# Attention side-work scheduling: denominator sum split in two, and auxiliary matmuls limited to every third step

A Trainium2 kernel in Tile, reviewed for correctness before it was run.

## The reference

~~~python
import numpy as np
import jax
import jax.numpy as jnp
def _softmax(x, axis=-1):
    return jax.nn.softmax(x, axis=axis)
def _gelu(x):
    return jax.nn.gelu(x, approximate=True)
def _silu(x):
    return jax.nn.silu(x)
def _sigmoid(x):
    return jax.nn.sigmoid(x)
def _layernorm(x, axis=-1, eps=1e-5):
    m = jnp.mean(x, axis=axis, keepdims=True)
    v = jnp.var(x, axis=axis, keepdims=True)
    return (x - m) / jnp.sqrt(v + eps)
def _scatter_add(tgt, idx, src, axis=0):
    return tgt.at[idx].add(src)
def _segment_sum(src, seg, n):
    return jax.ops.segment_sum(src, seg, n)
kernel_name = 'mk_conv_seq_d2_conv_nchw128_84f03d'
def setup_inputs(seed: int = 0):
    np.random.seed(seed)
    _w = jnp.asarray
    def _rec_inputs():
        import jax
        import jax.numpy as jnp
        _gk = jax.random.key(seed)
        x = -0.0005207 + 1.001 * jax.random.normal(jax.random.fold_in(_gk, 1), (4, 128, 64, 64), jnp.float32)
        return x
    x = _rec_inputs()
    def _L0_conv_setup():
        import jax, jax.numpy as jnp
        import numpy as np
        CHANNELS = 128
        NUM_HEADS = 4
        GROUPS = 8
        EPS = 1e-05
        def _group_norm(x, weight, bias):
            b, c, h, w = x.shape
            xg = x.reshape(b, GROUPS, -1)
            mean = jnp.mean(xg, axis=-1, keepdims=True)
            var = jnp.mean(jnp.square(xg - mean), axis=-1, keepdims=True)
            xn = ((xg - mean) * jax.lax.rsqrt(var + EPS)).reshape(b, c, h, w)
            return xn * weight[None, :, None, None] + bias[None, :, None, None]
        key = jax.random.key(seed)
        ks = jax.random.split(key, 3)
        b, c, h, w = (4, CHANNELS, 64, 64)
        x = jax.random.normal(ks[0], (b, c, h, w), dtype=jnp.float32)
        norm_w = jnp.ones((c,), dtype=jnp.float32)
        norm_b = jnp.zeros((c,), dtype=jnp.float32)
        qkv_w = jax.random.normal(ks[1], (3 * c, c), dtype=jnp.float32) * c ** (-0.5)
        qkv_b = jnp.zeros((3 * c,), dtype=jnp.float32)
        proj_w = jax.random.normal(ks[2], (c, c), dtype=jnp.float32) * c ** (-0.5)
        proj_b = jnp.zeros((c,), dtype=jnp.float32)
        return {'x': x, 'norm_w': norm_w, 'norm_b': norm_b, 'qkv_w': qkv_w, 'qkv_b': qkv_b, 'proj_w': proj_w, 'proj_b': proj_b}
    _L0_conv_all = _L0_conv_setup()
    _L0_conv_in = {k: v for k, v in _L0_conv_all.items() if k in ('norm_w', 'norm_b', 'qkv_w', 'qkv_b', 'proj_w', 'proj_b', )}
    del _L0_conv_all
    def _L1_conv_setup():
        import jax, jax.numpy as jnp
        import numpy as np
        NBITS = 3
        BN_EPS = 1e-05
        def lsq_quantize(w, alpha):
            Qn = -2 ** (NBITS - 1)
            Qp = 2 ** (NBITS - 1) - 1
            g = 1.0 / jnp.sqrt(float(w.size) * Qp)
            alpha_s = alpha * g + jax.lax.stop_gradient(alpha - alpha * g)
            wc = jnp.clip(w / alpha_s, Qn, Qp)
            wq = wc + jax.lax.stop_gradient(jnp.round(wc) - wc)
            return wq * alpha_s
        def conv3x3_decomposed(x, wq):
            B, C, H, W = x.shape
            xp = jnp.pad(x, ((0, 0), (0, 0), (1, 1), (1, 1)))
            out = jnp.zeros((B, wq.shape[0], H, W), dtype=x.dtype)
            for kh in range(3):
                for kw in range(3):
                    out = out + jnp.einsum('bchw,oc->bohw', xp[:, :, kh:kh + H, kw:kw + W], wq[:, :, kh, kw])
            return out
        def batchnorm(x, gamma, beta):
            mean = jnp.mean(x, axis=(0, 2, 3), keepdims=True)
            var = jnp.var(x, axis=(0, 2, 3), keepdims=True)
            xhat = (x - mean) * jax.lax.rsqrt(var + BN_EPS)
            return gamma[None, :, None, None] * xhat + beta[None, :, None, None]
        key = jax.random.key(seed)
        ks = jax.random.split(key, 4)
        B, C, H, W = (32, 128, 56, 56)
        x = jax.random.normal(ks[0], (B, C, H, W), dtype=jnp.float32)
        w1 = jax.random.normal(ks[1], (C, C, 3, 3), dtype=jnp.float32) * 0.05
        w2 = jax.random.normal(ks[2], (C, C, 3, 3), dtype=jnp.float32) * 0.05
        alpha1 = jnp.array([0.02], dtype=jnp.float32)
        alpha2 = jnp.array([0.02], dtype=jnp.float32)
        gamma1 = jnp.ones((C,), dtype=jnp.float32)
        beta1 = jnp.zeros((C,), dtype=jnp.float32)
        gamma2 = jnp.ones((C,), dtype=jnp.float32)
        beta2 = jnp.zeros((C,), dtype=jnp.float32)
        return {'x': x, 'w1': w1, 'alpha1': alpha1, 'gamma1': gamma1, 'beta1': beta1, 'w2': w2, 'alpha2': alpha2, 'gamma2': gamma2, 'beta2': beta2}
    _L1_conv_all = _L1_conv_setup()
    _L1_conv_in = {k: v for k, v in _L1_conv_all.items() if k in ('w1', 'alpha1', 'gamma1', 'beta1', 'w2', 'alpha2', 'gamma2', 'beta2', )}
    del _L1_conv_all
    return {
        "x": x,
        "L0_conv_norm_w": _L0_conv_in["norm_w"],
        "L0_conv_norm_b": _L0_conv_in["norm_b"],
        "L0_conv_qkv_w": _L0_conv_in["qkv_w"],
        "L0_conv_qkv_b": _L0_conv_in["qkv_b"],
        "L0_conv_proj_w": _L0_conv_in["proj_w"],
        "L0_conv_proj_b": _L0_conv_in["proj_b"],
        "L1_conv_w1": _L1_conv_in["w1"],
        "L1_conv_alpha1": _L1_conv_in["alpha1"],
        "L1_conv_gamma1": _L1_conv_in["gamma1"],
        "L1_conv_beta1": _L1_conv_in["beta1"],
        "L1_conv_w2": _L1_conv_in["w2"],
        "L1_conv_alpha2": _L1_conv_in["alpha2"],
        "L1_conv_gamma2": _L1_conv_in["gamma2"],
        "L1_conv_beta2": _L1_conv_in["beta2"],
    }
def reference(x, L0_conv_norm_w, L0_conv_norm_b, L0_conv_qkv_w, L0_conv_qkv_b, L0_conv_proj_w, L0_conv_proj_b, L1_conv_w1, L1_conv_alpha1, L1_conv_gamma1, L1_conv_beta1, L1_conv_w2, L1_conv_alpha2, L1_conv_gamma2, L1_conv_beta2):
    import jax
    import jax.numpy as jnp
    def _L0_conv_ref(x, norm_w, norm_b, qkv_w, qkv_b, proj_w, proj_b):
        import jax, jax.numpy as jnp
        import numpy as np
        CHANNELS = 128
        NUM_HEADS = 4
        GROUPS = 8
        EPS = 1e-05
        def _group_norm(x, weight, bias):
            b, c, h, w = x.shape
            xg = x.reshape(b, GROUPS, -1)
            mean = jnp.mean(xg, axis=-1, keepdims=True)
            var = jnp.mean(jnp.square(xg - mean), axis=-1, keepdims=True)
            xn = ((xg - mean) * jax.lax.rsqrt(var + EPS)).reshape(b, c, h, w)
            return xn * weight[None, :, None, None] + bias[None, :, None, None]
        b, c, h, w = x.shape
        heads = NUM_HEADS
        d = c // heads
        scale = d ** (-0.5)
        x_norm = _group_norm(x, norm_w, norm_b)
        qkv = jnp.einsum('oc,bchw->bohw', qkv_w, x_norm) + qkv_b[None, :, None, None]
        q, k, v = jnp.split(qkv, 3, axis=1)
        def to_heads(t):
            return t.reshape(b, heads, d, h * w).transpose(0, 1, 3, 2)
        q, k, v = (to_heads(q), to_heads(k), to_heads(v))
        attn = jnp.einsum('bhid,bhjd->bhij', q, k) * scale
        attn = jax.nn.softmax(attn, axis=-1)
        out = jnp.einsum('bhij,bhjd->bhid', attn, v)
        out = out.transpose(0, 1, 3, 2).reshape(b, c, h, w)
        out = jnp.einsum('oc,bchw->bohw', proj_w, out) + proj_b[None, :, None, None]
        return x + out
    def _L1_conv_ref(x, w1, alpha1, gamma1, beta1, w2, alpha2, gamma2, beta2):
        import jax, jax.numpy as jnp
        import numpy as np
        NBITS = 3
        BN_EPS = 1e-05
        def lsq_quantize(w, alpha):
            Qn = -2 ** (NBITS - 1)
            Qp = 2 ** (NBITS - 1) - 1
            g = 1.0 / jnp.sqrt(float(w.size) * Qp)
            alpha_s = alpha * g + jax.lax.stop_gradient(alpha - alpha * g)
            wc = jnp.clip(w / alpha_s, Qn, Qp)
            wq = wc + jax.lax.stop_gradient(jnp.round(wc) - wc)
            return wq * alpha_s
        def conv3x3_decomposed(x, wq):
            B, C, H, W = x.shape
            xp = jnp.pad(x, ((0, 0), (0, 0), (1, 1), (1, 1)))
            out = jnp.zeros((B, wq.shape[0], H, W), dtype=x.dtype)
            for kh in range(3):
                for kw in range(3):
                    out = out + jnp.einsum('bchw,oc->bohw', xp[:, :, kh:kh + H, kw:kw + W], wq[:, :, kh, kw])
            return out
        def batchnorm(x, gamma, beta):
            mean = jnp.mean(x, axis=(0, 2, 3), keepdims=True)
            var = jnp.var(x, axis=(0, 2, 3), keepdims=True)
            xhat = (x - mean) * jax.lax.rsqrt(var + BN_EPS)
            return gamma[None, :, None, None] * xhat + beta[None, :, None, None]
        residual = x
        out = conv3x3_decomposed(x, lsq_quantize(w1, alpha1))
        out = jax.nn.relu(batchnorm(out, gamma1, beta1))
        out = conv3x3_decomposed(out, lsq_quantize(w2, alpha2))
        out = batchnorm(out, gamma2, beta2)
        out = jax.nn.relu(out + residual)
        return out
    def _gn(v, G=32, eps=1e-5):
        B_, C_, H_, W_ = v.shape
        g = v.reshape(B_, G, C_ // G, H_, W_)
        m = jnp.mean(g, axis=(2, 3, 4), keepdims=True)
        s = jnp.var(g, axis=(2, 3, 4), keepdims=True)
        return ((g - m) / jnp.sqrt(s + eps)).reshape(v.shape)
    def _ln_c(v, eps=1e-6):
        m = jnp.mean(v, axis=1, keepdims=True)
        s = jnp.var(v, axis=1, keepdims=True)
        return (v - m) / jnp.sqrt(s + eps)
    def _ln_t(v, eps=1e-5):
        m = jnp.mean(v, axis=-1, keepdims=True)
        s = jnp.var(v, axis=-1, keepdims=True)
        return (v - m) / jnp.sqrt(s + eps)
    def _to_tokens(v):
        B_, C_, H_, W_ = v.shape
        return v.reshape(B_, C_, H_ * W_).transpose(0, 2, 1)
    def _from_tokens(t, like):
        B_, C_, H_, W_ = like.shape
        return t.transpose(0, 2, 1).reshape(B_, C_, H_, W_)
    x = _L0_conv_ref(x, L0_conv_norm_w, L0_conv_norm_b, L0_conv_qkv_w, L0_conv_qkv_b, L0_conv_proj_w, L0_conv_proj_b)
    x = _L1_conv_ref(x, L1_conv_w1, L1_conv_alpha1, L1_conv_gamma1, L1_conv_beta1, L1_conv_w2, L1_conv_alpha2, L1_conv_gamma2, L1_conv_beta2)
    return x
~~~

## The kernel before

This version passed the check below.

Parts that the change does not touch are left out, as marked.

~~~python
import math
from contextlib import ExitStack
import concourse.bass as bass
import concourse.tile as tile
from concourse import mybir
from concourse.masks import make_identity
from concourse._compat import with_exitstack
F32 = mybir.dt.float32
AF = mybir.ActivationFunctionType
ALU = mybir.AluOpType
AX = mybir.AxisListType
PSUM = bass.MemoryType.PSUM
P = 128
GROUP = 16
HEADS = 4
D = 32
TAPS = 9
FB = 512
EPS = 1e-5
QN, QP = -4.0, 3.0
SPLIT = 1.5 * 2.0**15
ROUND = 1.5 * 2.0**23
F32R = mybir.dt.float32r
I32 = mybir.dt.int32
LIMIT = 1e12
# ... lines 26 to 45 left out
):
    count = _fast(tc, x, norm_w, norm_b, qkv_wt, qkv_b, proj_wt, proj_b,
                  w1, alpha1, gamma1, beta1, w2, alpha2, gamma2, beta2, out, ctx)
    with tc.If(count > 0):
        _general(tc, x, norm_w, norm_b, qkv_wt, qkv_b, proj_wt, proj_b,
                 w1, alpha1, gamma1, beta1, w2, alpha2, gamma2, beta2, out)
def _fast(tc, x, norm_w, norm_b, qkv_wt, qkv_b, proj_wt, proj_b,
          w1, alpha1, gamma1, beta1, w2, alpha2, gamma2, beta2, out, outer):
    flag = outer.enter_context(tc.tile_pool(name="flag", bufs=1))
    cnt = flag.tile([1, 1], I32, name="cnt")
    with ExitStack() as ctx:
        ctx.enter_context(tc.manual_schedule())
        _fast_body(ctx, tc, x, norm_w, norm_b, qkv_wt, qkv_b, proj_wt, proj_b,
                   w1, alpha1, gamma1, beta1, w2, alpha2, gamma2, beta2, out, cnt)
    return tc.nc.values_load(cnt[0:1, 0:1], min_val=0, max_val=P)
def _fast_body(ctx, tc, x, norm_w, norm_b, qkv_wt, qkv_b, proj_wt, proj_b,
               w1, alpha1, gamma1, beta1, w2, alpha2, gamma2, beta2, out, cnt):
    nc = tc.nc
    B, C, H, W = x.shape
    assert C == P and W == 64
    N = H * W
    RB = FB // W
    NB = N // FB
    NK = N // P
    KB = FB // P
    SCALE = D ** -0.5
    PW = W + 2
    const = ctx.enter_context(tc.tile_pool(name="const", bufs=1))
    small = ctx.enter_context(tc.tile_pool(name="small", bufs=2))
    def column(v, name):
        t = const.tile([P, 1], F32, name=name)
        nc.gpsimd.dma_start(out=t, in_=v.rearrange("(c o) -> c o", o=1))
        return t
    gavg = const.tile([P, P], F32, name="gavg")
    nc.gpsimd.memset(gavg, 1.0 / GROUP)
# ... lines 81 to 85 left out
    mhalf = const.tile([P, 1], F32, name="mhalf")
    nc.gpsimd.memset(mhalf, -0.5)
    ones = const.tile([P, D], F32, name="ones")
    nc.gpsimd.memset(ones, 1.0)
    worst = const.tile([P, FB // D], F32, name="worst")
    nc.gpsimd.memset(worst, 0.0)
    nw, nb = column(norm_w, "nw"), column(norm_b, "nb")
    wqkv = const.tile([P, 3 * P], F32, name="wqkv")
    nc.gpsimd.dma_start(out=wqkv, in_=qkv_wt)
    bkq = const.tile([P, 2], F32, name="bkq")
    nc.gpsimd.dma_start(out=bkq[:, 0:1], in_=qkv_b[P : 2 * P].rearrange("(c o) -> c o", o=1))
    nc.gpsimd.dma_start(out=bkq[:, 1:2], in_=qkv_b[0:P].rearrange("(c o) -> c o", o=1))
    bv = const.tile([P, P], F32, name="bv")
    nc.gpsimd.dma_start(out=bv, in_=qkv_b[2 * P : 3 * P].partition_broadcast(P))
    wp = const.tile([P, P], F32, name="wp")
# ... lines 101 to 104 left out
    def rsqrt_eps(var, name):
        r = small.tile([P, 1], F32, name=name, tag="rs")
        nc.vector.tensor_scalar(r, var, EPS, None, ALU.add)
        nc.gpsimd.tensor_tensor(r, r, mhalf, ALU.pow)
        return r
    wq = [const.tile([P, TAPS, P], F32R, name=f"wq{i}") for i in range(2)]
    alpha_s = []
    gfac = 1.0 / math.sqrt(float(P * P * TAPS) * QP)
    def quant_tasks(pool):
        tasks = []
        for i, (w, alpha) in enumerate(((w1, alpha1), (w2, alpha2))):
            al = const.tile([P, 1], F32, name=f"al{i}")
            nc.gpsimd.dma_start(out=al, in_=alpha.partition_broadcast(P))
            t = {n: const.tile([P, 1], F32, name=f"{n}{i}")
# ... lines 119 to 131 left out
            for c in range(3):
                def taps(i=i, c=c, w=w, t=t):
                    tk, tq = (pool.tile([P, 2, FB], F32, name=f"t{n}{i}{c}", tag=n) for n in "kq")
# ... lines 135 to 137 left out
                    nc.vector.tensor_scalar(q0, wr, t["inv"], -8.0, ALU.mult, ALU.max)
                    nc.vector.tensor_scalar(q0, q0, 8.0, None, ALU.min)
                    nc.vector.tensor_scalar(qh, q0, SPLIT, None, ALU.add)
                    nc.vector.tensor_scalar(qh, qh, SPLIT, None, ALU.subtract)
# ... lines 142 to 146 left out
                    nc.vector.scalar_tensor_tensor(q0, wr, t["ninv"], q0, ALU.mult, ALU.add)
                    nc.vector.tensor_scalar(q0, q0, QN, QP, ALU.max, ALU.min)
                    nc.vector.tensor_scalar(q0, q0, ROUND, None, ALU.add)
                    nc.vector.tensor_scalar(wq[i][:, 3 * c : 3 * c + 3, :], q0, ROUND, None,
                                            ALU.subtract)
                tasks.append(taps)
        return tasks
    dram = ctx.enter_context(tc.tile_pool(name="dram", bufs=1, space=bass.MemoryType.DRAM))
    kpool = ctx.enter_context(tc.tile_pool(name="kpool", bufs=NB + 1))
    pss = ctx.enter_context(tc.tile_pool(name="pss", bufs=3, space=PSUM))
    psa = ctx.enter_context(tc.tile_pool(name="psa", bufs=2, space=PSUM))
    y0 = [dram.tile([P, N], F32, name=f"y0_{b}") for b in range(B)]
    BR = 2 * RB
    KW = (BR + 2) * PW
    att = ExitStack()
    vpool = att.enter_context(tc.tile_pool(name="vpool", bufs=NB + 1))
    qpool = att.enter_context(tc.tile_pool(name="qpool", bufs=2))
    stage = att.enter_context(tc.tile_pool(name="stage", bufs=1))
    xpool = att.enter_context(tc.tile_pool(name="xpool", bufs=3))
    ppool = att.enter_context(tc.tile_pool(name="ppool", bufs=9))
    rpool = att.enter_context(tc.tile_pool(name="rpool", bufs=1))
    wpool = att.enter_context(tc.tile_pool(name="wpool", bufs=1))
    def stack_tile(name):
        return kpool.tile([P, KW], F32R, name=name, tag="k")
    def f32(t):
        return t.bitcast(F32)
    def x_chunk(b, j):
        return x[b].rearrange("c h w -> c (h w)")[:, j * FB : (j + 1) * FB]
    def load_x(b, j):
        t = xpool.tile([P, FB], F32, name=f"x{b}_{j}", tag="x")
        nc.sync.dma_start(out=t, in_=x_chunk(b, j))
        return t
    norm = {}
    def norm_parts(b, st):
        mv = small.tile([P, 2], F32, name=f"mv{b}", tag="mv")
        mean = small.tile([P, 1], F32, name=f"mean{b}", tag="mean")
        dv = small.tile([P, 1], F32, name=f"dv{b}", tag="dv")
        gm = {}
        def one():
            nc.vector.bn_aggr(mv, st.rearrange("p j s -> p (j s)"))
            gm[0] = psa.tile([P, FB], F32, name=f"gm{b}", tag="a")
            nc.tensor.matmul(gm[0][:, 0:1], gavg, mv[:, 0:1], start=True, stop=True)
        def two():
            nc.vector.tensor_copy(mean, gm[0][:, 0:1])
# ... lines 191 to 193 left out
        def three():
            gm[1] = psa.tile([P, FB], F32, name=f"gv{b}", tag="a")
            nc.tensor.matmul(gm[1][:, 0:1], gavg, dv, start=True, stop=True)
        def four():
            r = rsqrt_eps(gm[1][:, 0:1], f"gr{b}")
            a = small.tile([P, 1], F32, name=f"ga{b}", tag="ga")
            nc.vector.tensor_tensor(a, r, nw, ALU.mult)
            c = small.tile([P, 1], F32, name=f"gc{b}", tag="gc")
            nc.vector.tensor_tensor(c, mean, a, ALU.mult)
            nc.vector.tensor_tensor(c, nb, c, ALU.subtract)
            wn = wpool.tile([P, 3 * P], F32, name=f"wn{b}", tag="wn")
            nc.vector.tensor_scalar(wn, wqkv, a, None, ALU.mult)
            cb = wpool.tile([P, P], F32, name=f"cb{b}", tag="cb")
            nc.vector.tensor_copy(cb, c.to_broadcast([P, P]))
            norm[b] = [wn, c, cb]
        def five():
            wn, c, cb = norm[b]
            gm[2] = psa.tile([P, FB], F32, name=f"gb{b}", tag="a")
            nc.tensor.matmul(gm[2][:, 0:1], wqkv[:, P : 2 * P], c, start=True, stop=True)
            nc.tensor.matmul(gm[2][:, 1:2], wqkv[:, 0:P], c, start=True, stop=True)
            nc.tensor.matmul(gm[2][:, P : 2 * P], cb, wqkv[:, 2 * P : 3 * P], start=True, stop=True)
        def six():
            b2 = wpool.tile([P, 2], F32, name=f"b2_{b}", tag="b2")
            nc.vector.tensor_tensor(b2, gm[2][:, 0:2], bkq, ALU.add)
            bvn = wpool.tile([P, P], F32, name=f"bvn{b}", tag="bvn")
            nc.vector.tensor_tensor(bvn, gm[2][:, P : 2 * P], bv, ALU.add)
            norm[b] = norm[b][0], b2, bvn
        return one, two, three, four, five, six
    kd, qd, vd = {}, {}, {}
    qs, ks, vs = {}, {}, {}
    def banded(out, w, x):
        for c in range(HEADS):
            cs = slice(c * D, (c + 1) * D)
            nc.tensor.matmul(out[cs, :], w[:, cs], x, start=True, stop=True)
    def project_parts(b, j, xin, start=False):
        kd[b, j] = dram.tile([2, P, FB], F32, name=f"kd{b}_{j}")
        qd[b, j] = dram.tile([2, P, FB], F32, name=f"qd{b}_{j}")
        vd[b, j] = dram.tile([P, FB], F32, name=f"vd{b}_{j}")
        ps = {}
        def bank(what):
            if start:
                t = pss.tile([P, 2, FB], F32, name=f"p{what}{b}_{j}", tag="s")
                return t[:, 0, :]
            return psa.tile([P, FB], F32, name=f"p{what}{b}_{j}", tag="a")
        def staged(n, what):
            if start:
                t = ppool.tile([P, HEADS, FB], F32, name=f"{what}st{b}_{j}", tag="p")[:, :n, :]
            else:
                t = stage.tile([P, n, FB], F32, name=f"{what}st{b}_{j}", tag=what)
            return t
        def mm(what, o):
            ps[what] = bank(what)
            banded(ps[what], norm[b][0][:, o : o + P], xin())
        def parts(what, o, dst):
            t = staged(2, what)
            bias = norm[b][1][:, o : o + 1]
            hi, lo = (t[:, i, :].bitcast(F32R) for i in range(2))
            nc.scalar.activation(hi, ps[what], AF.Identity, bias=bias)
            nc.vector.scalar_tensor_tensor(lo, ps[what], bias, t[:, 0, :], ALU.add, ALU.subtract)
            nc.sync.dma_start(out=dst[b, j].rearrange("s p n -> p s n"), in_=t)
        def mmv():
# ... lines 255 to 258 left out
        def evac_v():
# ... lines 260 to 263 left out
            nc.sync.dma_start(out=vd[b, j], in_=v)
        return [lambda: mm("k", P), lambda: parts("k", 0, kd),
                lambda: mm("q", 0), lambda: parts("q", 1, qd), mmv, evac_v]
    def load_k(b, j):
# ... lines 268 to 272 left out
    def load_v(b, j):
        v = vs[b, j] = vpool.tile([P, KB, P], F32, name=f"v{b}_{j}", tag="v")
        nc.sync.dma_start(out=v.rearrange("p i f -> p (i f)"), in_=vd[b, j])
    def load_q(b, j):
        q = qs[b, j] = qpool.tile([P, 2, 2, FB], F32R, name=f"q{b}_{j}", tag="q")
# ... lines 278 to 281 left out
    blocks = [(b, qb) for b in range(B) for qb in range(NB)]
    pts, acc, rsum, msum = {}, {}, {}, {}
    MOVED = range(0, NK - 6, 5)
    def scores(pair):
        step, half = divmod(pair, 2)
        n, kt = divmod(step, NK)
        b, qb = blocks[n]
        q, k = qs[b, qb], ks[b, kt // KB]
        c0 = (kt % KB) * P
        if half == 0:
            pts[step] = ppool.tile([P, HEADS, FB], F32, name=f"p{n}_{kt}", tag="p")
        s = pss.tile([P, 2, FB], F32, name=f"s{n}_{kt}_{half}", tag="s")
        for part in range(2):
            for i in range(2):
                r = slice(64 * i, 64 * (i + 1))
                nc.tensor.matmul(s[:, i, :], k[r, half, c0 : c0 + P], q[r, half, part, :],
                                 start=(part == 0), stop=(part == 1))
        nc.scalar.activation(pts[step][:, 2 * half : 2 * half + 2, :], s, AF.Exp, scale=SCALE)
    def weights(step):
        n, kt = divmod(step, NK)
        v = vs[blocks[n][0], kt // KB]
        pt = pts[step]
        if kt == 0:
            acc[n] = psa.tile([P, FB], F32, name=f"acc{n}", tag="a")
        for h in range(HEADS):
            nc.tensor.matmul(acc[n][h * D : (h + 1) * D, :], v[:, kt % KB, h * D : (h + 1) * D],
                             pt[:, h, :], start=(kt == 0), stop=(kt == NK - 1))
        if kt in MOVED:
            if kt == 0:
                msum[n] = rpool.tile([P, HEADS, FB], F32, name=f"rm{n}", tag="rm")
                nc.sync.dma_start(out=msum[n], in_=pt)
            else:
                nc.gpsimd.dma_start(out=msum[n], in_=pt, accum_op=ALU.add)
        elif kt == 2:
            rsum[n] = rpool.tile([P, HEADS, FB], F32, name=f"r{n}", tag="r")
            nc.vector.tensor_tensor(rsum[n], pts[step - 1], pt, ALU.add)
        elif kt > 2:
            nc.vector.tensor_tensor(rsum[n], rsum[n], pt, ALU.add)
    def finish_parts(n):
        b, qb = blocks[n]
        av = rpool.tile([P, FB], F32, name=f"av{n}", tag="av")
        rc = rpool.tile([P, FB], F32, name=f"rc{n}", tag="rc")
        t = {}
        def copy():
            nc.scalar.copy(av, acc[n])
        def total():
            t["l"] = psa.tile([P, FB], F32, name=f"l{n}", tag="a")
            for r in (msum[n], rsum[n]):
                for h in range(HEADS):
                    nc.tensor.matmul(t["l"][h * D : (h + 1) * D, :], ones, r[:, h, :],
                                     start=(r is msum[n]), stop=(r is rsum[n]))
            t["ls"] = stage.tile([P, 1, FB], F32, name=f"ls{n}", tag="v")[:, 0, :]
            nc.scalar.copy(t["ls"], t["l"])
        def spread():
            t["lq"] = rpool.tile([P, FB // D], F32, name=f"lq{n}", tag="lq")
            nc.sync.dma_start(out=t["lq"], in_=t["ls"][0:P:D, :])
        def invert():
            t["rq"] = rpool.tile([P, FB // D], F32, name=f"rq{n}", tag="rq")
            nc.vector.reciprocal(t["rq"], t["lq"])
            t["rd"] = dram.tile([HEADS, FB], F32, name=f"rd{n}")
            nc.sync.dma_start(out=t["rd"].rearrange("h (j c) -> (h j) c", c=FB // D), in_=t["rq"])
            nc.vector.tensor_tensor(worst, worst, t["lq"], ALU.add)
            nc.vector.tensor_tensor(worst, worst, t["rq"], ALU.add)
        def gather():
            for h in range(HEADS):
                nc.sync.dma_start(out=rc[h * D : (h + 1) * D, :],
                                  in_=t["rd"][h].partition_broadcast(D))
        def weigh():
            nc.vector.tensor_tensor(av, av, rc, ALU.mult)
        def residual():
            t["x"] = load_x(b, qb)
        def project():
            t["o"] = psa.tile([P, FB], F32, name=f"po{n}", tag="a")
            banded(t["o"], wp, av)
        def store():
            nc.vector.scalar_tensor_tensor(t["x"], t["o"], bp, t["x"], ALU.add, ALU.add)
            nc.sync.dma_start(out=y0[b][:, qb * FB : (qb + 1) * FB], in_=t["x"])
        return dict(copy=copy, total=total, spread=spread, invert=invert, gather=gather,
                    weigh=weigh, residual=residual, project=project, store=store)
    def band_tile(name):
        return stack_tile(name).rearrange("p (r w) -> p r w", w=PW)
    def border(t, g):
        nc.gpsimd.memset(f32(t)[:, :, 0:1], 0.0)
# ... lines 365 to 368 left out
        if r1 > H:
            nc.gpsimd.memset(f32(t)[:, BR + 1, 1 : 1 + W], 0.0)
        lo, hi = max(r0, 0), min(r1, H)
        return f32(t)[:, lo - r0 : hi - r0, 1 : 1 + W], lo, hi
    def split(t, name):
        hi, lo = band_tile(f"hi{name}"), band_tile(f"lo{name}")
        nc.vector.tensor_copy(hi, f32(t))
        nc.vector.tensor_tensor(lo, f32(t), f32(hi), ALU.subtract)
        return hi, lo
    raw, ready = {}, {}
    def load_band(b, g):
# ... lines 380 to 384 left out
    PRE = 4
    halves = [ppool.tile([P, HEADS, FB], F32, name=f"xh{i}", tag="p") for i in range(2)]
# ... lines 387 to 389 left out
    st = small.tile([P, NB, 6], F32, name="st0", tag="st")
# ... lines 391 to 394 left out
    def first_chunk(j, start):
        return project_parts(0, j, lambda: halves[j // 4][:, j % 4, :], start)
    def load_kv(b, j):
        load_k(b, j)
        load_v(b, j)
    for j in range(PRE):
        for f in first_chunk(j, True):
            f()
        load_k(0, j)
# ... lines 404 to 406 left out
    def schedule(n, before):
        b, qb = blocks[n]
        todo = []
        def add(kt, where, f):
            todo.append((kt, where, f))
        if before:
            add(3, "a", before["total"])
            add(4, "", before["spread"])
            add(6, "", before["invert"])
            add(7, "", before["gather"])
            add(9, "", before["weigh"])
            add(10, "a", before["project"])
            add(11, "", before["store"])
        if n + 1 < len(blocks) and qb < NB - 1:
            add(2, "", lambda: load_q(b, qb + 1))
        if b + 1 < B and qb == NB - 1:
            add(26, "", lambda: load_q(b + 1, 0))
        def chunk(kt, fs, gap, wait):
# ... lines 425 to 427 left out
        if n == 0:
            for j in range(PRE, NB):
                kt = 4 * (j - PRE)
                chunk(kt, first_chunk(j, False), 1, 1)
                add(kt + 1, "", lambda j=j: load_k(0, j))
                add(kt + 3, "", lambda j=j: load_v(0, j))
        if b + 1 < B:
            if qb == 1:
                st = small.tile([P, NB, 6], F32, name=f"st{b + 1}", tag="st")
# ... lines 437 to 440 left out
                        lambda j=j: nc.vector.bn_stats(st[:, j, :], xs[j]))
                for kt, f in zip((25, 26, 27, 28, 29, 30), norm_parts(b + 1, st)):
                    add(kt, "a" if kt % 2 else "", f)
            for j, kt in {2: ((0, 13), (1, 22)), 3: ((2, 13), (3, 22)), 4: ((4, 17),),
                          5: ((5, 17),), 6: ((6, 17),), 7: ((7, 17),)}.get(qb, ()):
                xt = {}
                add(kt - 6, "", lambda j=j, xt=xt: xt.update({0: load_x(b + 1, j)}))
                chunk(kt, project_parts(b + 1, j, lambda xt=xt: xt[0]), 3, 1)
            if qb == NB - 1:
                for j in range(NB - 1):
                    add(4 * j + 1, "", lambda j=j: load_kv(b + 1, j))
        if b > 0 and qb == 0:
            add(1, "", lambda: load_kv(b, NB - 1))
        if b == B - 1 and qb in (1, 2):
            for i, f in enumerate(qtasks[:7] if qb == 1 else qtasks[7:]):
                add(12 + 2 * i, "", f)
        if n == len(blocks) - 1:
# ... lines 458 to 460 left out
            add(24, "", lambda: split_band(0, 1))
        return sorted(todo, key=lambda t: t[0])
    qtasks = quant_tasks(stage)
    steps = len(blocks) * NK
    at = {"pair": 0, "step": 0}
    todo, parts = [], {}
    def side(where, kt):
        while todo and todo[0][0] <= kt and todo[0][1] in (where, ""):
            todo.pop(0)[2]()
    def run_scores(count):
        for _ in range(min(count, 2 * steps - at["pair"])):
            scores(at["pair"])
            at["pair"] += 1
        side("q", at["step"] % NK)
    def run_weights(count):
        for _ in range(min(count, steps - at["step"])):
            n, kt = divmod(at["step"], NK)
            if kt == 0:
                todo[:] = [(-1, w, f) for _, w, f in todo] + schedule(n, parts.get(n - 1))
            weights(at["step"])
            at["step"] += 1
            if kt == NK - 2:
                parts[n] = finish_parts(n)
                parts[n]["residual"]()
            if kt == NK - 1:
                parts[n]["copy"]()
            else:
                side("a", kt)
    run_scores(2)
    while at["step"] < steps:
        for s, w in ((3, 1), (3, 2)):
            run_scores(s)
            run_weights(w)
    for t in todo:
        t[2]()
    bandlist = [(b, g) for b in range(B) for g in range(H // BR)]
    def conv(parts, ps, j, w):
        hi, lo = parts
        n = 0
        for part in (hi, lo):
            for tap in range(TAPS):
                kh, kw = divmod(tap, 3)
                nc.tensor.matmul(ps[:, j, :].rearrange("p (r w) -> p r w", w=W), w[:, tap, :],
                                 part[:, j * RB + kh : j * RB + kh + RB, kw : kw + W],
                                 start=(n == 0), stop=(n == 2 * TAPS - 1))
                n += 1
    def conv_tile(i, b, g):
        return pss.tile([P, 2, FB], F32, name=f"c{i}_{b}_{g}", tag="s")
    early = [conv_tile(0, *bandlist[m]) for m in range(2)]
    last = parts[len(blocks) - 1]
    conv(ready[0, 0, 0], early[0], 0, wq[0])
    last["total"]()
    for what in ("spread", "invert", "gather", "weigh"):
        last[what]()
    conv(ready[0, 0, 0], early[0], 1, wq[0])
    load_band(*bandlist[2])
    conv(ready[0, 0, 1], early[1], 0, wq[0])
    last["project"]()
    last["store"]()
    conv(ready[0, 0, 1], early[1], 1, wq[0])
    split_band(*bandlist[2])
    big = small.tile([P, 1], F32, name="big")
    nc.vector.tensor_reduce(big, worst, AX.X, ALU.max)
    bad = small.tile([P, 1], F32, name="bad")
    nc.vector.tensor_scalar(bad, big, LIMIT, None, ALU.is_gt)
    nbad = psa.tile([P, FB], F32, name="nbad", tag="a")
    nc.tensor.matmul(nbad[0:1, 0:1], bad, ones[:, 0:1], start=True, stop=True)
    nc.vector.tensor_copy(cnt, nbad[0:1, 0:1])
    att.close()
    mid = ctx.enter_context(tc.tile_pool(name="mid", bufs=1))
    cv = [mid.tile([P, N], F32, name=f"cv{b}") for b in range(B)]
    def batch_norm(i, st):
        mv = small.tile([P, 2], F32, name=f"bmv{i}", tag="mv")
        nc.vector.bn_aggr(mv, st.rearrange("p j s -> p (j s)"))
        v = small.tile([P, 1], F32, name=f"bv{i}", tag="dv")
        nc.vector.tensor_scalar(v, mv[:, 1:2], alpha_s[i], alpha_s[i], ALU.mult, ALU.mult)
        r = rsqrt_eps(v, f"br{i}")
        a = small.tile([P, 1], F32, name=f"ba{i}", tag="ga")
        nc.vector.tensor_scalar(a, r, alpha_s[i], bn[i][0], ALU.mult, ALU.mult)
        c = small.tile([P, 1], F32, name=f"bc{i}", tag="gc")
        nc.vector.tensor_tensor(c, mv[:, 0:1], a, ALU.mult)
        nc.vector.tensor_tensor(c, bn[i][1], c, ALU.subtract)
        return a, c
    def layer(i, prepare, done):
        st = mid.tile([P, B * NB, 6], F32, name=f"st{i}")
        for m, (b, g) in enumerate(bandlist):
# ... lines 547 to 551 left out
            for j in range(2):
                c = 2 * g + j
                dst = cv[b][:, c * FB : (c + 1) * FB]
                nc.scalar.copy(dst, ps[:, j, :])
                nc.vector.bn_stats(st[:, b * NB + c, :], dst)
        return batch_norm(i, st)
    def first(m):
        if m + 3 < len(bandlist):
            load_band(*bandlist[m + 3])
        if m + 2 < len(bandlist) and m > 0:
            split_band(*bandlist[m + 2])
    a1, c1 = layer(0, first, early)
    def relu_rows(b, g, t, r0, r1):
        inner, lo, hi = t["inner"]
        a, e = max(r0 + g * BR - 1, lo), min(r1 + g * BR - 1, hi)
        nc.scalar.activation(inner[:, a - lo : e - lo, :],
                             cv[b].rearrange("p (h w) -> p h w", w=W)[:, a:e, :], AF.Relu,
# ... lines 569 to 580 left out
    HN = N // 4
    res = {}
    def load_res(b, i):
        if b < B - 1:
            t = mid.tile([P, HN], F32, name=f"res{b}_{i}")
# ... lines 586 to 624 left out
):
    nc = tc.nc
    B, C, H, W = x.shape
    assert C == P and W == 64
    N = H * W
    RB = FB // W
    NB = N // FB
    NK = N // P
    SCALE = D ** -0.5
    const = ctx.enter_context(tc.tile_pool(name="const", bufs=1))
    small = ctx.enter_context(tc.tile_pool(name="small", bufs=2))
    xp = [const.tile([P, H + 2, W + 2], F32, name=f"xp{b}") for b in range(B)]
    def rows(t, r, n):
        return t[:, 1 + r : 1 + r + n, 1 : 1 + W]
    def zero_border(eng, t):
        eng.memset(t[:, 0, :], 0.0)
# ... lines 641 to 643 left out
    Q = H // 4
# ... lines 645 to 648 left out
    def column(v, name):
        t = const.tile([P, 1], F32, name=name)
        nc.gpsimd.dma_start(out=t, in_=v.rearrange("(c o) -> c o", o=1))
        return t
    ident = const.tile([P, P], F32, name="ident")
    make_identity(nc, ident)
    gavg = const.tile([P, P], F32, name="gavg")
# ... lines 656 to 661 left out
    mhalf = const.tile([P, 1], F32, name="mhalf")
    nc.gpsimd.memset(mhalf, -0.5)
    wqk = const.tile([P, 2, 2, 2, 64], F32, name="wqk")
    nc.gpsimd.memset(wqk, 0.0)
    bqk = const.tile([P, 2, 2], F32, name="bqk")
# ... lines 667 to 681 left out
    wv = const.tile([P, P], F32, name="wv")
    nc.gpsimd.dma_start(out=wv, in_=qkv_wt[:, 2 * P : 3 * P])
    bv = const.tile([P, P], F32, name="bv")
    nc.gpsimd.dma_start(out=bv, in_=qkv_b[2 * P : 3 * P].partition_broadcast(P))
    wp = const.tile([P, P], F32, name="wp")
# ... lines 687 to 692 left out
    def rsqrt_eps(var, name):
        r = small.tile([P, 1], F32, name=name, tag="rs")
        nc.vector.tensor_scalar(r, var, EPS, None, ALU.add)
        nc.gpsimd.tensor_tensor(r, r, mhalf, ALU.pow)
        return r
    wq = [const.tile([P, TAPS, P], F32, name=f"wq{i}") for i in range(2)]
    gfac = 1.0 / math.sqrt(float(P * P * TAPS) * QP)
    with tc.tile_pool(name="quant", bufs=1) as qp:
        for i, (w, alpha) in enumerate(((w1, alpha1), (w2, alpha2))):
            wr = qp.tile([P, TAPS, P], F32, name=f"wr{i}", tag="wr", bufs=2)
            nc.scalar.dma_start(out=wr, in_=w)
            al = small.tile([P, 1], F32, name=f"al{i}")
            nc.gpsimd.dma_start(out=al, in_=alpha.partition_broadcast(P))
            ag = small.tile([P, 1], F32, name=f"ag{i}")
            nc.vector.tensor_scalar(ag, al, gfac, None, ALU.mult)
            a_s = small.tile([P, 1], F32, name=f"a_s{i}")
            nc.vector.tensor_tensor(a_s, al, ag, ALU.subtract)
            nc.vector.tensor_tensor(a_s, ag, a_s, ALU.add)
            a_c = small.tile([P, 1], F32, name=f"a_c{i}")
            nc.vector.tensor_scalar(a_c, a_s, 4097.0, None, ALU.mult)
            a_h = small.tile([P, 1], F32, name=f"a_h{i}")
            nc.vector.tensor_tensor(a_h, a_c, a_s, ALU.subtract)
            nc.vector.tensor_tensor(a_h, a_c, a_h, ALU.subtract)
            a_l = small.tile([P, 1], F32, name=f"a_l{i}")
            nc.vector.tensor_tensor(a_l, a_s, a_h, ALU.subtract)
            inv = small.tile([P, 1], F32, name=f"inv{i}")
            nc.vector.reciprocal(inv, a_s)
            ninv = small.tile([P, 1], F32, name=f"ninv{i}")
            nc.vector.tensor_scalar(ninv, inv, -1.0, None, ALU.mult)
            q0 = qp.tile([P, TAPS, P], F32, name=f"q0{i}", tag="q0")
            nc.vector.tensor_scalar(q0, wr, inv, -8.0, ALU.mult, ALU.max)
            nc.vector.tensor_scalar(q0, q0, 8.0, None, ALU.min)
            qh = qp.tile([P, TAPS, P], F32, name=f"qh{i}", tag="qh")
            nc.vector.tensor_scalar(qh, q0, SPLIT, None, ALU.add)
            nc.vector.tensor_scalar(qh, qh, SPLIT, None, ALU.subtract)
            ql = qp.tile([P, TAPS, P], F32, name=f"ql{i}", tag="ql")
# ... lines 729 to 733 left out
            nc.vector.scalar_tensor_tensor(q0, wr, ninv, q0, ALU.mult, ALU.add)
            nc.vector.tensor_scalar(q0, q0, QN, QP, ALU.max, ALU.min)
            nc.vector.tensor_scalar(q0, q0, ROUND, None, ALU.add)
            nc.vector.tensor_scalar(wq[i], q0, ROUND, a_s, ALU.subtract, ALU.mult)
    with ExitStack() as att:
        big = att.enter_context(tc.tile_pool(name="big", bufs=1))
        pex = att.enter_context(tc.tile_pool(name="pex", bufs=2))
        ps1 = att.enter_context(tc.tile_pool(name="ps1", bufs=1, space=PSUM))
        ps2 = att.enter_context(tc.tile_pool(name="ps2", bufs=2, space=PSUM))
        psa = att.enter_context(tc.tile_pool(name="psa", bufs=2, space=PSUM))
        va = big.tile([P, NK, 2, 3 * D], F32, name="va")
        nc.gpsimd.memset(va[:, :, :, D : 2 * D], 1.0)
        xn, qk = {}, {}
        def group_norm(b):
            st = small.tile([P, NB, 6], F32, name=f"st{b}", tag="st")
            for j in range(NB):
                nc.vector.bn_stats(st[:, j, :], rows(xp[b], j * RB, RB))
            mv = small.tile([P, 2], F32, name=f"mv{b}", tag="mv")
            nc.vector.bn_aggr(mv, st.rearrange("p j s -> p (j s)"))
            gm = psa.tile([P, FB], F32, name=f"gm{b}", tag="acc")
            nc.tensor.matmul(gm[:, 0:1], gavg, mv[:, 0:1], start=True, stop=True)
            mean = small.tile([P, 1], F32, name=f"mean{b}", tag="mean")
            nc.vector.tensor_copy(mean, gm[:, 0:1])
            dv = small.tile([P, 1], F32, name=f"dv{b}", tag="dv")
# ... lines 758 to 760 left out
            gv = psa.tile([P, FB], F32, name=f"gv{b}", tag="acc")
            nc.tensor.matmul(gv[:, 0:1], gavg, dv, start=True, stop=True)
            r = rsqrt_eps(gv[:, 0:1], f"gr{b}")
            a = small.tile([P, 1], F32, name=f"ga{b}", tag="ga")
            nc.vector.tensor_tensor(a, r, nw, ALU.mult)
            c = small.tile([P, 1], F32, name=f"gc{b}", tag="gc")
            nc.vector.tensor_tensor(c, mean, a, ALU.mult)
            nc.vector.tensor_tensor(c, nb, c, ALU.subtract)
            xn[b] = big.tile([P, N], F32, name=f"xn{b}", tag="xn")
# ... lines 770 to 775 left out
        def project_qk(b, pr):
            for t in range(2):
                dst = big.tile([P, N], F32, name=f"qk{t}_{b}_{pr}", tag=f"qk{t}{pr}")
                qk[b, pr, t] = dst
                for j in range(NB // 2):
                    ps = ps2.tile([P, 2, FB], F32, name=f"pqk{b}_{pr}_{t}_{j}", tag="s2")
                    for i in range(2):
                        nc.tensor.matmul(
                            ps[:, i, :],
                            wqk[:, t, pr].rearrange("p h d -> p (h d)"),
                            xn[b][:, (2 * j + i) * FB : (2 * j + i + 1) * FB],
                            start=True, stop=True,
                        )
                    o = dst[:, 2 * j * FB : 2 * (j + 1) * FB]
# ... lines 790 to 794 left out
        def project_v(b):
            for g in range(NK // 4):
                ps = psa.tile([P, 4, P], F32, name=f"pv{b}_{g}", tag="acc")
                for i in range(4):
                    kt = 4 * g + i
                    nc.tensor.matmul(ps[:, i, :], xn[b][:, kt * P : (kt + 1) * P], wv,
                                     start=True, stop=True)
                for h in range(HEADS):
                    c0 = (h % 2) * 2 * D
                    nc.vector.tensor_tensor(
# ... lines 805 to 810 left out
        def max_step(blk, s):
# ... lines 812 to 814 left out
            if s == 0:
                maxima[blk] = small.tile([P, 4, 2], F32, name=f"nmx{b}_{qb}_{pr}", tag="nmx")
            if kb == 0:
                maxima["part"] = small.tile([P, 2, NB], F32, name=f"mx{b}_{qb}_{pr}_{i}", tag="mx")
            mx = maxima["part"]
            ps = ps1.tile([P, 2, FB], F32, name=f"s1_{b}_{qb}_{pr}_{s}", tag="s1")
            c0 = qb * FB + i * P
            for h in range(2):
                nc.tensor.matmul(
                    ps[:, h, :],
                    q[h * 64 : (h + 1) * 64, c0 : c0 + P],
                    k[h * 64 : (h + 1) * 64, kb * FB : (kb + 1) * FB],
                    start=True, stop=True,
                )
            nc.vector.tensor_reduce(mx[:, :, kb], ps, AX.X, ALU.max)
            if kb == NB - 1:
                nc.vector.tensor_reduce(maxima[blk][:, i, :], mx, AX.X, ALU.max, negate=True)
            if s == 4 * NB - 1:
                nmx = maxima.pop(blk)
                pm = psa.tile([P, FB], F32, name=f"pm{b}_{qb}_{pr}", tag="acc")
                for h in range(2):
                    row = slice(h * 64 + D, h * 64 + D + 1)
                    for j in range(4):
                        nc.tensor.matmul(pm[row, j * P : (j + 1) * P], nmx[:, j, h : h + 1], ident,
                                         start=True, stop=True)
                for h in range(2):
                    row = slice(h * 64 + D, h * 64 + D + 1)
                    nc.vector.tensor_copy(q[row, qb * FB : (qb + 1) * FB], pm[row, :])
        def exp_step(blk, kt):
            b, qb, pr = blk
            q, k = qk[b, pr, 0], qk[b, pr, 1]
            ps = ps2.tile([P, 2, FB], F32, name=f"s2_{b}_{qb}_{pr}_{kt}", tag="s2")
            for h in range(2):
                nc.tensor.matmul(
                    ps[:, h, :],
                    k[h * 64 : (h + 1) * 64, kt * P : (kt + 1) * P],
                    q[h * 64 : (h + 1) * 64, qb * FB : (qb + 1) * FB],
                    start=True, stop=True,
                )
            pt = pex.tile([P, 2, FB], F32, name=f"p_{b}_{qb}_{pr}_{kt}", tag="pt")
            nc.scalar.activation(pt, ps, AF.Exp, scale=SCALE)
            return pt
        def av_step(blk, kt, pt, acc):
            for h in range(2):
                nc.tensor.matmul(
                    acc[h * 64 : (h + 1) * 64, :],
                    va[:, kt, blk[2], h * D : h * D + 2 * D],
                    pt[:, h, :],
                    start=(kt == 0), stop=(kt == NK - 1),
                )
        attn = {}
        def finish(blk, acc):
            b, qb, pr = blk
            if pr == 0:
                attn[b, qb] = pex.tile([P, FB], F32, name=f"at{b}_{qb}", tag="at")
            at = attn[b, qb]
            av = pex.tile([P, FB], F32, name=f"av{b}_{qb}_{pr}", tag="av", bufs=1)
            nc.scalar.copy(av, acc)
            rc = pex.tile([P, FB], F32, name=f"rc{b}_{qb}_{pr}", tag="rc", bufs=1)
            def normalize(h, j):
# ... lines 875 to 877 left out
                o = pr * 64 + h * D
                nc.vector.tensor_tensor(at[o : o + D, cs], av[vs, cs], rc[vs, cs], ALU.mult)
            def project():
                ps = psa.tile([P, FB], F32, name=f"po{b}_{qb}", tag="acc")
                nc.tensor.matmul(ps, wp, at, start=True, stop=True)
                xr = rows(xp[b], qb * RB, RB)
                nc.vector.scalar_tensor_tensor(
                    xr, ps.rearrange("p (r w) -> p r w", w=W), bp, xr, ALU.add, ALU.add)
            tasks = [lambda h=h, j=j: normalize(h, j) for h in range(2) for j in range(4)]
            if pr == 1:
                tasks += [lambda: None, project]
            return tasks
        blocks = [(b, qb, pr) for b in range(B) for qb in range(NB) for pr in range(2)]
        group_norm(0)
# ... lines 892 to 897 left out
        for n, blk in enumerate(blocks):
            nxt = blocks[n + 1] if n + 1 < len(blocks) else None
            new = nxt is not None and nxt[0] != blk[0]
            if new:
                group_norm(nxt[0])
                project_qk(nxt[0], 0)
            acc = psa.tile([P, FB], F32, name=f"acc{n}", tag="acc")
# ... lines 905 to 922 left out
    mid = ctx.enter_context(tc.tile_pool(name="mid", bufs=1))
    outs = ctx.enter_context(tc.tile_pool(name="outs", bufs=3))
    psc = ctx.enter_context(tc.tile_pool(name="psc", bufs=6, space=PSUM))
    hp = [mid.tile([P, H + 2, W + 2], F32, name=f"hp{b}") for b in range(B)]
    for b in range(B):
        zero_border(nc.gpsimd, hp[b])
    def conv(b, j, src, w):
        ps = psc.tile([P, RB, W], F32, name="cv", tag="cv")
# ... lines 931 to 935 left out
    def batch_norm(i, st):
        mv = small.tile([P, 2], F32, name=f"bmv{i}", tag="mv")
        nc.vector.bn_aggr(mv, st.rearrange("p j s -> p (j s)"))
        r = rsqrt_eps(mv[:, 1:2], f"br{i}")
        a = small.tile([P, 1], F32, name=f"ba{i}", tag="ga")
        nc.vector.tensor_tensor(a, r, bn[i][0], ALU.mult)
        c = small.tile([P, 1], F32, name=f"bc{i}", tag="gc")
# ... lines 943 to 945 left out
    st = mid.tile([P, B * NB, 6], F32, name="st1")
# ... lines 947 to 957 left out
    st = mid.tile([P, B * NB, 6], F32, name="st2")
# ... lines 959 to 965 left out
    for b in range(B):
        for j in range(4):
            y = outs.tile([P, Q, W], F32, name=f"y{b}_{j}", tag="y")
# ... lines 969 to 972 left out
_INS = ["x", "L0_conv_norm_w", "L0_conv_norm_b", "L0_conv_qkv_w", "L0_conv_qkv_b", "L0_conv_proj_w",
        "L0_conv_proj_b", "L1_conv_w1", "L1_conv_alpha1", "L1_conv_gamma1", "L1_conv_beta1",
        "L1_conv_w2", "L1_conv_alpha2", "L1_conv_gamma2", "L1_conv_beta2"]
_OUTS = [((4, 128, 64, 64), "float32")]
def kernel(**inputs):
# ... lines 978 to 984 left out
    for name in _INS:
# ... lines 986 to 992 left out
        args.append(nc.dram_tensor(f"in_{name}_dram", a.shape, _mybir.dt.from_np(a.dtype), kind="ExternalInput").ap())
    for i, (shape, dtype) in enumerate(_OUTS):
        dt = _mybir.dt.from_np(_np.dtype(dtype))
        args.append(nc.dram_tensor(f"out_{i}_dram", shape, dt, kind="ExternalOutput").ap())
# ... lines 997 to 1002 left out
~~~

## The change

The fast path interleaves side work (softmax denominators, output projection, next-image normalisation and q/k/v projection) with a stream of score and weight matmuls. This version splits the denominator sum into `total1` (the DMA-accumulated part) and `total2` (the VectorE part). It lets at most one matmul-bearing side task run per call of `side`, and only after a single-step `run_weights(1)`, with a denser allowance in block 0. The target steps of the finishing tasks and of the first projection chunks are moved to fit the new slots, so that TensorE gets small, evenly spread extra work.

~~~diff
--- before.py
+++ after.py
@@ -323,14 +323,18 @@
         rc = rpool.tile([P, FB], F32, name=f"rc{n}", tag="rc")
         t = {}
         def copy():
             nc.scalar.copy(av, acc[n])
-        def total():
-            t["l"] = psa.tile([P, FB], F32, name=f"l{n}", tag="a")
-            for r in (msum[n], rsum[n]):
-                for h in range(HEADS):
-                    nc.tensor.matmul(t["l"][h * D : (h + 1) * D, :], ones, r[:, h, :],
-                                     start=(r is msum[n]), stop=(r is rsum[n]))
+        def total(r, first):
+            if first:
+                t["l"] = psa.tile([P, FB], F32, name=f"l{n}", tag="a")
+            for h in range(HEADS):
+                nc.tensor.matmul(t["l"][h * D : (h + 1) * D, :], ones, r[:, h, :],
+                                 start=first, stop=not first)
+        def total1():
+            total(msum[n], True)
+        def total2():
+            total(rsum[n], False)
             t["ls"] = stage.tile([P, 1, FB], F32, name=f"ls{n}", tag="v")[:, 0, :]
             nc.scalar.copy(t["ls"], t["l"])
         def spread():
             t["lq"] = rpool.tile([P, FB // D], F32, name=f"lq{n}", tag="lq")
@@ -355,9 +359,9 @@
             banded(t["o"], wp, av)
         def store():
             nc.vector.scalar_tensor_tensor(t["x"], t["o"], bp, t["x"], ALU.add, ALU.add)
             nc.sync.dma_start(out=y0[b][:, qb * FB : (qb + 1) * FB], in_=t["x"])
-        return dict(copy=copy, total=total, spread=spread, invert=invert, gather=gather,
+        return dict(copy=copy, total1=total1, total2=total2, spread=spread, invert=invert, gather=gather,
                     weigh=weigh, residual=residual, project=project, store=store)
     def band_tile(name):
         return stack_tile(name).rearrange("p (r w) -> p r w", w=PW)
     def border(t, g):
@@ -409,15 +413,16 @@
         todo = []
         def add(kt, where, f):
             todo.append((kt, where, f))
         if before:
-            add(3, "a", before["total"])
-            add(4, "", before["spread"])
-            add(6, "", before["invert"])
-            add(7, "", before["gather"])
-            add(9, "", before["weigh"])
-            add(10, "a", before["project"])
-            add(11, "", before["store"])
+            add(2, "a", before["total1"])
+            add(3, "a", before["total2"])
+            add(6, "", before["spread"])
+            add(8, "", before["invert"])
+            add(9, "", before["gather"])
+            add(11, "", before["weigh"])
+            add(12, "a", before["project"])
+            add(13, "", before["store"])
         if n + 1 < len(blocks) and qb < NB - 1:
             add(2, "", lambda: load_q(b, qb + 1))
         if b + 1 < B and qb == NB - 1:
             add(26, "", lambda: load_q(b + 1, 0))
@@ -440,9 +445,9 @@
                     add(3 * j + 3, "",
                         lambda j=j: nc.vector.bn_stats(st[:, j, :], xs[j]))
                 for kt, f in zip((25, 26, 27, 28, 29, 30), norm_parts(b + 1, st)):
                     add(kt, "a" if kt % 2 else "", f)
-            for j, kt in {2: ((0, 13), (1, 22)), 3: ((2, 13), (3, 22)), 4: ((4, 17),),
+            for j, kt in {2: ((0, 7), (1, 20)), 3: ((2, 7), (3, 20)), 4: ((4, 17),),
                           5: ((5, 17),), 6: ((6, 17),), 7: ((7, 17),)}.get(qb, ()):
                 xt = {}
                 add(kt - 6, "", lambda j=j, xt=xt: xt.update({0: load_x(b + 1, j)}))
                 chunk(kt, project_parts(b + 1, j, lambda xt=xt: xt[0]), 3, 1)
@@ -463,18 +468,20 @@
     qtasks = quant_tasks(stage)
     steps = len(blocks) * NK
     at = {"pair": 0, "step": 0}
     todo, parts = [], {}
-    def side(where, kt):
-        while todo and todo[0][0] <= kt and todo[0][1] in (where, ""):
+    def side(kt, product):
+        while todo and todo[0][0] <= kt and (product or todo[0][1] == ""):
+            where = todo[0][1]
             todo.pop(0)[2]()
+            if where:
+                break
     def run_scores(count):
         for _ in range(min(count, 2 * steps - at["pair"])):
             scores(at["pair"])
             at["pair"] += 1
-        side("q", at["step"] % NK)
     def run_weights(count):
-        for _ in range(min(count, steps - at["step"])):
+        for i in range(min(count, steps - at["step"])):
             n, kt = divmod(at["step"], NK)
             if kt == 0:
                 todo[:] = [(-1, w, f) for _, w, f in todo] + schedule(n, parts.get(n - 1))
             weights(at["step"])
@@ -484,9 +491,9 @@
                 parts[n]["residual"]()
             if kt == NK - 1:
                 parts[n]["copy"]()
             else:
-                side("a", kt)
+                side(kt, count == 1 or (n == 0 and i == 1))
     run_scores(2)
     while at["step"] < steps:
         for s, w in ((3, 1), (3, 2)):
             run_scores(s)
@@ -508,10 +515,10 @@
         return pss.tile([P, 2, FB], F32, name=f"c{i}_{b}_{g}", tag="s")
     early = [conv_tile(0, *bandlist[m]) for m in range(2)]
     last = parts[len(blocks) - 1]
     conv(ready[0, 0, 0], early[0], 0, wq[0])
-    last["total"]()
-    for what in ("spread", "invert", "gather", "weigh"):
+    last["total1"]()
+    for what in ("total2", "spread", "invert", "gather", "weigh"):
         last[what]()
     conv(ready[0, 0, 0], early[0], 1, wq[0])
     load_band(*bandlist[2])
     conv(ready[0, 0, 1], early[1], 0, wq[0])
~~~

## The check

The check is the build for the chip, then a run in the instruction-level simulator with its race detector on. The run must end, and the outputs must be finite and agree with the reference within bounds. The ways it can end:

A. it passes
B. a data race: two accesses to the same memory (SBUF, PSUM or DRAM) that nothing orders, a PSUM bank conflict among them
C. a semaphore race: a wait that different increments can meet, or an increment or clear that is not ordered with a wait and can change what the wait sees
D. deadlock or hang: instructions wait on each other for ever, whether the build finds the cycle, the simulator stops, or the run times out
E. NaN or inf turns up in an output or on the way
F. wrong values: finite, but they differ from the reference by more than the check allows
G. a read of memory that was never written or still holds another tile's data, or an access out of bounds
H. the build refuses the kernel: no space, an operand or instruction that the hardware rules do not allow, or a check of the builder such as low-precision accumulation
I. the chip stops the program with an error

## The review, before the run

**Product slots.** `run_weights` alternates counts 1 and 2, so `count == 1` holds exactly when the global step is a multiple of 3. With NK = 32 that means kt ≡ n (mod 3). At kt = 31 `copy` runs and `side` is not called. Blocks with n≡0 have slots 0, 3, …, 30; n≡1 has 1, 4, …, 28; n≡2 has 2, 5, …, 29. Block 0 has about twice as many.

**Safe points**
- Accumulation in `l`: `start=first` opens each 32-partition quadrant once and `total2` closes it. Other matmuls in between go to other banks. The Trainium skill, "PSUM — Partial Sum Buffer", says a start clears only its own bank and quadrants.
- Block 0: twelve "a" tasks finish by about kt 17. `load_k(0,7)` comes well before the scores of kt 28.
- Two-chunk blocks: 3 + 6 = 9 "a" tasks against 10 or 11 slots.
- At kt 13, `store` sorts before `mmv`, because it was added first. `project` and `mmv` therefore do not overlap in `psa`.
- `xpool`: the residual plus one chunk tile is 2 of 3.
- `load_q(b+1, 0)` at 26 follows `mmv` (23 to 25) and precedes the next block's first scores, issued after kt 29 or 30.
- Tail: `total1` then `total2` run in order, and the convolutions around them use `pss`.

**Slots held across blocks.** `rpool` has `bufs=1`. At kt 0 the `msum[n]` DMA waits for `total1` of n-1. At kt 2 the VectorE add that first writes `rsum[n]` waits for `total2` of n-1 to read `rsum[n-1]`. VectorE, in code order under `manual_schedule`, is therefore stopped from kt 2 until `total2`. Previously that was one step, since `total` ran at kt 3. Now `total2` runs at kt 5, 6 or 7.

With no leftovers this fits `ppool`. At kt 7 TensorE needs `pts` 0 to 7, which is 8 of 9 slots.

**Leftovers from `norm_parts`: the least trusted place.** The parts sit at 25 to 30, with `one`, `three` and `five` marked "a". For n = 1 the slots are …, 25, 28.
- `one` runs at 25 and `two` at 26.
- `three` runs at 28 and `four` at 29.
- `five` finds no slot, so `five` and `six` carry into block 2 with kt = -1.

Block 2 has n≡2, so its first slot is kt 2. `side` runs after `weights`, giving this code order:
1. `weights` at kt 2 emits the `rsum[2]` add on VectorE, which waits for `total2` of block 1.
2. `five` runs and its matmuls write `gm[2]`. `psa` has two slots: `acc[2]` holds one and `gm[2]` takes the other.
3. At kt 3 another VectorE add is emitted, then `six`. Its `nc.vector.tensor_tensor(b2, gm[2][:, 0:2], bkq, ALU.add)` and the `bvn` add are the only readers of `gm[2]`. Both stand behind the stopped add.
4. At kt 5 `total1` asks `psa` for `l`. `acc[2]` lives until kt 31 and `gm[2]` waits for `six`.

The cycle is: the `rsum[2]` add waits for `total2`; `total2` stands behind `total1` on TensorE; `total1` waits for the slot of `gm[2]`; that slot waits for `six`; `six` stands behind the `rsum[2]` add.

Block 9 (slots 27, 30) leaves `four`, `five` and `six`. In block 10 `five` runs at kt 1 and `six` after `weights` of kt 2, so the same cycle forms. Block 17 escapes: `five` runs at kt 0 and `six` at kt 1 of block 18.

The old `side` ran each "a" task at its own kt, so nothing spilled over. The only escape here would be a scheduler that moves `six` ahead of the blocked add, and `manual_schedule` speaks against that. A slot cycle like this is found at build.

No wrong values or unwritten reads are seen. Dependencies and semaphores are generated by the framework.

Chances: A 0.17, B 0.02, C 0.01, D 0.74, E 0.01, F 0.02, G 0.01, H 0.02, I 0.00.

Forecast: D

## The result

The version deadlocked.

~~~text
DeadlockException: Deadlock detected!
Tile rm2_1914 (needed by I-1915, InstDMACopy from kernel.py::312) is waiting for a slot of tag 'rm' of pool 'rpool' (bufs=1); all of that tag's slots are held by rm1_1227.
Tile r2_1944 (needed by I-1945, InstTensorTensor from kernel.py::317) is waiting for a slot of tag 'r' of pool 'rpool' (bufs=1); all of that tag's slots are held by r1_1278.
Tile l1_2010 (needed by I-2011, InstMatmult from kernel.py::331) is waiting for a slot of tag 'a' of pool 'psa' (bufs=2); all of that tag's slots are held by acc2_1909, gb1_1946.
If the tiles on a line above must be live at the same time, raise bufs= for their tag or give some of them another tag.
  line 1004, in kernel: with _tile.TileContext(nc) as tc:
~~~

## The repair

A later version passed the same check. Against the failing version:

~~~diff
--- before.py
+++ after.py
@@ -157,20 +157,21 @@
     psa = ctx.enter_context(tc.tile_pool(name="psa", bufs=2, space=PSUM))
     y0 = [dram.tile([P, N], F32, name=f"y0_{b}") for b in range(B)]
     BR = 2 * RB
     KW = (BR + 2) * PW
     att = ExitStack()
     vpool = att.enter_context(tc.tile_pool(name="vpool", bufs=NB + 1))
     qpool = att.enter_context(tc.tile_pool(name="qpool", bufs=2))
     stage = att.enter_context(tc.tile_pool(name="stage", bufs=1))
     xpool = att.enter_context(tc.tile_pool(name="xpool", bufs=3))
-    ppool = att.enter_context(tc.tile_pool(name="ppool", bufs=9))
+    ppool = att.enter_context(tc.tile_pool(name="ppool", bufs=8))
     rpool = att.enter_context(tc.tile_pool(name="rpool", bufs=1))
+    sums = att.enter_context(tc.tile_pool(name="sums", bufs=2))
     wpool = att.enter_context(tc.tile_pool(name="wpool", bufs=1))
     def stack_tile(name):
         return kpool.tile([P, KW], F32R, name=name, tag="k")
     def f32(t):
         return t.bitcast(F32)
     def x_chunk(b, j):
         return x[b].rearrange("c h w -> c (h w)")[:, j * FB : (j + 1) * FB]
     def load_x(b, j):
         t = xpool.tile([P, FB], F32, name=f"x{b}_{j}", tag="x")
@@ -307,19 +308,19 @@
             nc.tensor.matmul(acc[n][h * D : (h + 1) * D, :], v[:, kt % KB, h * D : (h + 1) * D],
                              pt[:, h, :], start=(kt == 0), stop=(kt == NK - 1))
         if kt in MOVED:
             if kt == 0:
                 msum[n] = rpool.tile([P, HEADS, FB], F32, name=f"rm{n}", tag="rm")
                 nc.sync.dma_start(out=msum[n], in_=pt)
             else:
                 nc.gpsimd.dma_start(out=msum[n], in_=pt, accum_op=ALU.add)
         elif kt == 2:
-            rsum[n] = rpool.tile([P, HEADS, FB], F32, name=f"r{n}", tag="r")
+            rsum[n] = sums.tile([P, HEADS, FB], F32, name=f"r{n}", tag="r")
             nc.vector.tensor_tensor(rsum[n], pts[step - 1], pt, ALU.add)
         elif kt > 2:
             nc.vector.tensor_tensor(rsum[n], rsum[n], pt, ALU.add)
     def finish_parts(n):
         b, qb = blocks[n]
         av = rpool.tile([P, FB], F32, name=f"av{n}", tag="av")
         rc = rpool.tile([P, FB], F32, name=f"rc{n}", tag="rc")
         t = {}
         def copy():
@@ -408,20 +409,20 @@
         if j == 0:
             load_q(0, 0)
         load_v(0, j)
     def schedule(n, before):
         b, qb = blocks[n]
         todo = []
         def add(kt, where, f):
             todo.append((kt, where, f))
         if before:
-            add(2, "a", before["total1"])
-            add(3, "a", before["total2"])
+            add(0, "a", before["total1"])
+            add(2, "a", before["total2"])
             add(6, "", before["spread"])
             add(8, "", before["invert"])
             add(9, "", before["gather"])
             add(11, "", before["weigh"])
             add(12, "a", before["project"])
             add(13, "", before["store"])
         if n + 1 < len(blocks) and qb < NB - 1:
             add(2, "", lambda: load_q(b, qb + 1))
         if b + 1 < B and qb == NB - 1:
~~~

## Which parts matter

Each of these was run through the same check:

- only the part of the repair at lines 166 to 168 (from `ppool = att.enter_context(tc.tile_pool(name="ppool", bufs=9))`) of the failing version: deadlocked, as before
- only the part of the repair at lines 417 to 418 (from `add(2, "a", before["total1"])`) of the failing version: deadlocked, as before
- the repair without its part at lines 316 to 316 (from `rsum[n] = rpool.tile([P, HEADS, FB], F32, name=f"r{n}", tag="r")`) of the failing version: deadlocked, as before
- the repair without its part at lines 417 to 418 (from `add(2, "a", before["total1"])`) of the failing version: passed the check

## Why

**The fault.** The new `side` lets a matmul task run only when `product` is true, and it executes `break` after one such task. Outside block 0, `side(kt, count == 1 or (n == 0 and i == 1))` makes `product` true on every third global step. The `norm_parts` tasks still carry kt 25 to 30, so the slots can run out and leave tasks for the next block. `rsum` and `psa` do not allow for that.

**Block 1.** Its global steps start at 32, so the matmul slots fall at kt 1, 4, …, 25, 28. Step 31 runs `copy` instead of `side`.
- `one` takes kt 25 and `two` runs at 26.
- `three` takes kt 28 and `four` runs at 29.
- `five` finds no slot, so `five` and `six` go to block 2 with kt -1, ahead of its own tasks.

**Block 2.** Its slots fall at kt 2, 5, 8. Counted out in code order:
1. At kt 0, `weights` takes `acc2`, and the first DMA into `rm2` is emitted.
2. At kt 2, `weights` emits the VectorE add that first writes `r2`. Then `side` runs `five`, which writes `gb1`. The message agrees: `r2_1944` precedes `gb1_1946`.
3. At kt 3, another `rsum` add is emitted, then `six`, the only reader of `gb1`.
4. At kt 5, `total1` of block 1 first writes `l1`. `total2` of block 1 is due at kt 8.

**The cycle.**
- The `r2` add, early in VectorE's order, needs the only `r` slot. `r1` holds it until `total2`, which is later.
- `total2` follows `total1` on TensorE, and both use `l1`.
- `l1` needs a `psa` slot, and `acc2` and `gb1` hold both. `acc2` lives to the end of the block.
- `gb1` is released only after `six`, which stands behind the `r2` add on VectorE.

The line about `rm2` is a consequence. It waits for `total1` to read `rm1`, and the cycle closes without it.

The earlier version called `side("a", kt)` after every step but kt 31, so the norm and finishing tasks kept their own kt. `five` ran at 29, `six` at 30 and `total` at 3, so `gb1` never met `l1`.

**The repair.** The effective line is `rsum[n] = sums.tile(...)`, with `sums` declared at `bufs=2`. `r2` can then take the slot that `r0` left, since block 0's `total2` ran back in block 1. VectorE passes the add, `six` reads `gb1`, and `l1` gets its slot. This removes one wait from the cycle, so it is a cure.

The runs decide the rest.
- The pool lines alone still deadlock, because nothing uses `sums` while `rsum` stays in `rpool`.
- The repair without the `rsum` line deadlocks.
- The new times for `total1` and `total2` alone deadlock: `five`, at kt -1, still takes block 2's first slot.
- The repair without those times passes, so they are not needed for the cure.

Lowering `ppool` to 8 balances space. A `p` tile is 4 × 512 × 4 = 8192 bytes per partition, and so is an `r` tile. `sums` adds two of them, while `rpool` and `ppool` give up one each.

**Not settled.** Whether `ppool` had to shrink was not run. The same cycle can be counted for block 10, where `five` lands at kt 1 and `six` after the add of kt 2, but the message names only the first case. Moving the norm tasks earlier so that none spill over was not run.

## On a chip

The build stops here, so no program reaches a chip. If these engine streams were emitted with these waits, VectorE and TensorE would wait for each other for ever: that follows from the cycle in the code, and the Trainium skill's "Debugging Trainium Hangs" lists an unsatisfiable set of waits as a cause of hangs, but no chip run is shown.

## The review in hindsight

The review was right, and the slot waits in its cycle are among those the tool printed: `r2` held up by `r1`, and `l1` held up by `acc2` and `gb1`. The deciding step was to list the matmul slots per block from the alternating counts 1 and 2, and to put the unchanged `norm_parts` times against them: "`five` finds no slot, so `five` and `six` carry into block 2 with kt = -1." The second was placing `six` after the blocked `rsum` add in VectorE's order.

One line under "Safe points" is incomplete: "Two-chunk blocks: 3 + 6 = 9 "a" tasks against 10 or 11 slots." Block 2 also inherits `five`, so it has ten tasks for its ten slots, 2 to 29. That does not touch the forecast, but the review's own leftover count would have shown it.

## What to carry to other kernels

When a change limits when queued tasks may run, recount every task's real step in every block, including those that spill into the next one. For each spilled task, ask which tile it keeps alive and which engine its releasing instruction stands on. Under a manual schedule, a one-slot tile whose next first write comes, in code order, before the last read of its predecessor stops the engine that makes that write until the read has run, so anything emitted after it on that engine cannot release other slots before then. Here a second buffer for that tile broke the cycle, while moving the reader's scheduled step alone did not.
